# A change to a kernel

A Trainium2 kernel in raw Bass. Each change is traced through the code before it is run; then its result is given, and at the end why.

## The inputs

The reference program's inputs, by name, type and shape:

~~~text
x: float32 [64, 128, 128]
ctx_1024: float32 [64, 120, 128]
L0_attn_sink_bias: float32 []
L0_attn_Wq: float32 [128, 128]
L0_attn_bq: float32 [128]
L0_attn_Wk: float32 [32, 128]
L0_attn_bk: float32 [32]
L0_attn_Wv: float32 [32, 128]
L0_attn_bv: float32 [32]
L0_attn_Wo: float32 [128, 128]
L0_attn_bo: float32 [128]
L0_xattn_wq: float32 [128, 128]
L0_xattn_bq: float32 [128]
L0_xattn_wk: float32 [128, 128]
L0_xattn_bk: float32 [128]
L0_xattn_wv: float32 [128, 128]
L0_xattn_bv: float32 [128]
L0_xattn_wo: float32 [128, 128]
L0_xattn_bo: float32 [128]
L0_ffn_router_w: float32 [16, 128]
L0_ffn_gate_up_w: float32 [16, 128, 256]
L0_ffn_down_w: float32 [16, 128, 128]
L0_ffn_shared_gate_w: float32 [256, 128]
L0_ffn_shared_up_w: float32 [256, 128]
L0_ffn_shared_down_w: float32 [128, 256]
~~~

## The kernel

This version passes the check below. Parts that the changes do not touch are left out, as marked.

~~~python
from contextlib import ExitStack
import numpy as np
import concourse.bass as bass
from concourse import mybir
F32 = mybir.dt.float32
F16 = mybir.dt.float16
BF16 = mybir.dt.bfloat16
U32 = mybir.dt.uint32
I32 = mybir.dt.int32
ALU = mybir.AluOpType
ACT = mybir.ActivationFunctionType
AX = mybir.AxisListType
TILES, P, D = 64, 128, 128
SK = 120
H, KV, HD = 8, 2, 16
WIN = 32
XH, XD = 16, 8
E, EH = 16, 128
SH = 256
EPS = 1e-5
FP16_MIN = -65504.0
REGION = TILES * P + P
DUMMY = E * REGION
BLOCKS = (2 * TILES * P + E * (P - 1)) // P + 1
PAIRS = BLOCKS // 2
SPARE = BLOCKS - 2 * TILES
ROWS = DUMMY + SPARE * P
W = D + 1
TOKENS = TILES * P
RING = 8
GRING = 4
SKEW = {"ln1": -2, "sproj": -1, "self": 0, "ln2": 0, "xproj": 1, "cross": 2, "xout": 3, "ln3": 3, "ffn": 4}
FIRST_STEP, LAST_STEP = -2, TILES + 3
AHEAD = 4
CONSTANTS = 14
EARLY = 6
LOOP_FROM, LOOP_TO = 5, TILES - 2
PACKS = {
    "first": (("ident", P), ("small", 64), ("bq", 1), ("bk", 1), ("xbq", 1), ("xbk", 1), ("sink", 1), ("bv", KV * HD), ("bo", D), ("wq", P), ("wk", P), ("wv", KV * HD)),
    "second": (("wo", D), ("xbv", D), ("xbo", D), ("xwq", D), ("xwk", D), ("xwv", D), ("xwo", D), ("router", E)),
    "third": (("shared", 2 * SH), ("shared_down", 2 * D)),
}
def constants():
    p = np.arange(P)
    band = (p[None, :] <= p[:, None]) & (p[None, :] > p[:, None] - WIN)
    small = np.zeros((P, 64), np.float32)
    small[:, 0:2] = 2 * p[:, None] + np.arange(2)
    small[:, 42] = np.where(p < TILES, p * P, 2 * TOKENS)
    small[:, 38:42] = (p[:, None] % 64 // HD) == np.arange(4)
    small[:, 2:6] = (p[:, None] % 32 // XD) == np.arange(4)
    small[:, 6:22] = np.arange(E)
    small[:, 22:38] = np.arange(E) * REGION
    return {
        "c_band": np.concatenate([np.eye(P), np.where(band, 0.0, FP16_MIN)], 1).astype(np.float16),
        "c_tri": np.concatenate([p[:, None] < p[None, :], np.ones((P, P))], 1).astype(np.float16),
        "small": small, "ident": np.eye(P, dtype=np.float32),
        "c_dest": (2 * (np.arange(TILES)[None, :, None] * P + p[:, None, None]) + np.arange(2)).astype(np.uint32),
        "c_fill": np.concatenate([np.zeros(((E + SPARE) * P, D)), 2 * TOKENS + np.arange((E + SPARE) * P)[:, None]], 1).astype(np.uint32),
    }
def decoder_program(nc, A, out):
    sent = nc.dram_tensor("sent_rows", [ROWS, W], F32, kind="Internal").ap()
    made = nc.dram_tensor("made_rows", [2 * TOKENS + (E + SPARE) * P, D], F32, kind="Internal").ap()
    with ExitStack() as ctx:
        def sb(name, shape, dt=F32):
            return ctx.enter_context(nc.sbuf_tensor(name, shape, dt))
        def sem(name):
            return ctx.enter_context(nc.semaphore(name))
        X = sb("X", [P, TILES, D])
        ctx_now = sb("ctx_now", [SK, D])
        packs_sb = {name: sb("pack_" + name, [P, sum(n for _, n in parts)]) for name, parts in PACKS.items()}
# ... lines 71 to 76 left out
        w_sq, w_sk, w_sv, w_so, w_xq, w_xk, w_xv, w_xo = (part[n] for n in "wq wk wv wo xwq xwk xwv xwo".split())
        w_router, w_shared, ident, small = part["router"], part["shared"], part["ident"], part["small"]
        w_sdown = part["shared_down"].rearrange("p (c d) -> p c d", c=2)
        b_q, b_k, bx_q, bx_k, sink, b_v, b_o, bx_v, bx_o = (part[n] for n in "bq bk xbq xbk sink bv bo xbv xbo".split())
        b_q4 = sb("b_q4", [P, 1])
        w_up = sb("w_up", [P, E, 2 * EH])
        w_down = sb("w_down", [P, E, D])
        band = sb("band", [P, 2, P], F16); tri = sb("tri", [P, 2, P], F16)
        half_s, half_x, iota_e, base0 = small[:, 38:42], small[:, 2:6], small[:, 6:22], small[:, 22:38]
        block_no, step_no = small[:, 0:2], small[:, 42:43]
        minus_half = sb("minus_half", [P, 1])
        dest = sb("dest", [P, TILES, 2], U32)
        bk_half = sb("bk_half", [P, 4]); bxk_half = sb("bxk_half", [P, 4]); minus_sink = sb("minus_sink", [P, 1])
        ones_s = sb("ones_s", [P, 2, 32]); ones_x = sb("ones_x", [P, 4, 32])
        stats = {n: sb(f"stats_{n}", [P, 6]) for n in ("ln1", "ln2", "ln3")}
        mv = {n: sb(f"mv_{n}", [P, 2]) for n in ("ln1", "ln2", "ln3")}
        var = {n: sb(f"var_{n}", [P, 1]) for n in ("ln1", "ln2", "ln3")}
        rstd = {n: sb(f"rstd_{n}", [P, 1]) for n in ("ln1", "ln2", "ln3")}
        xn = {n: sb(f"xn_{n}", [P, D]) for n in ("ln1", "ln2", "ln3")}
        shift = {n: sb(f"shift_{n}", [P, 1]) for n in ("ln1", "ln2", "ln3")}
        rows_sent = sb("rows_sent", [P, 2, W])
        xT_s = sb("xT_s", [P, P]); q_s = sb("q_s", [P, P]); k_s = sb("k_s", [P, 4, P])
        v_s = sb("v_s", [P, KV, 2, 32])
        rowmax = sb("rowmax", [P, H]); nmax_s = sb("nmax_s", [P, H]); esink = sb("esink", [P, H, HD]); z_s = sb("z_s", [P, H, P]); e_s = sb("e_s", [P, H, P])
        rden_s = sb("rden_s", [P, P]); oT_s = sb("oT_s", [P, P]); xb_s = sb("xb_s", [P, D])
        xcT = sb("xcT", [P, P + SK]); q_x = sb("q_x", [P, P]); k_x = sb("k_x", [P, 4, SK])
        v_x = sb("v_x", [P, 4, 4, 32])
        max_x = sb("max_x", [P, XH]); z_x = sb("z_x", [P, XH, SK]); e_x = sb("e_x", [P, XH, P])
        rden_x = sb("rden_x", [P, P]); oT_x = sb("oT_x", [P, P]); xb_x = sb("xb_x", [P, D])
        xT_f = sb("xT_f", [P, P]); th_f = sb("th_f", [P, SH]); g_f = sb("g_f", [P, SH]); h_f = sb("h_f", [P, SH]); hT_f = sb("hT_f", [P, 2, P])
# ... lines 107 to 109 left out
        GATE = sb("GATE", [P, TILES, 2])
# ... lines 111 to 118 left out
        PS = ctx.enter_context(nc.psum_tensor("PS", [P, 8, 512], F32))
        SC = [PS[:, 0:2, :], PS[:, 2:4, :]]
        TR = [PS[:, 4, :], PS[:, 5, :]]
        M0, M1, M2, M3 = (PS[:, b, :] for b in (6, 7, 2, 3))
# ... lines 123 to 131 left out
        S = {n: sem(n) for n in names}
# ... lines 133 to 140 left out
        def entry(row, j):
            return table[0:1, row, j:j + 1] if isinstance(j, int) else table[0:1, row, bass.ds(j, 1)]
        def steps_of(eng, body):
            for i in range(FIRST_STEP, LOOP_FROM):
                body(i)
            with eng.Fori(LOOP_FROM, LOOP_TO) as i:
                body(i)
            for i in range(LOOP_TO, LAST_STEP + 1):
                body(i)
        def runs(stage, i):
            return not isinstance(i, int) or 0 <= i - SKEW[stage] < TILES
        def done(stage, i):
            n = i - SKEW[stage] + 1
            return max(0, min(TILES, n)) if isinstance(i, int) else n
        def before(stage, i):
            return done(stage, i - 1)
        def wait(eng, name, n, per=1):
            if isinstance(n, int) and n <= 0:
                return
            eng.wait_ge(S[name], n * per if per != 1 else n)
        def tile(buf, stage, i):
            t = i - SKEW[stage]
            return buf[:, t, :] if isinstance(t, int) else buf[:, bass.ds(t, 1), :].rearrange("p a d -> p (a d)")
        def passed(eng):
            eng.sem_inc(S["passed"], 1)
        def met(eng):
            eng.wait_ge(S["s_const"], CONSTANTS)
        def wait_part(eng, name, n, parts, c):
            eng.wait_ge(S[name], n * parts - (parts - 1 - c))
        def pairs_of(eng, body):
            for j in range(2 * RING):
                body(j, j % RING)
            with eng.Fori(2, PAIRS // RING) as r:
                for u in range(RING):
                    body(r * RING + u, u)
            for j in range(PAIRS, PAIRS + 3):
                body(j, j % RING)
        def own_block(v):
            a = v[0:SK]
            return bass.AP(tensor=a.tensor, offset=a.offset, ap=[[4 * 4 * 32, SK], [4 * 32, 4], [32 + XD, 4], [1, XD]])
        def fill_tail(eng, e):
            r = eng.value_load(tail[0:1, e:e + 1], min_val=0, max_val=DUMMY - P)
            eng.dma_start(sent[bass.ds(r, P), :], A["c_fill"][e * P:(e + 1) * P, :].bitcast(F32)).then_inc(S[f"tail{e // 2}"], 16)
        block = ctx.enter_context(nc.Block())
        @block.sync
        def _(sp):
            for dst, src in ((packs_sb["first"], A["first"]), (packs_sb["second"], A["second"])):
                sp.dma_start(dst[:], src).then_inc(S["w_early"], 16)
            for t in range(AHEAD):
                sp.dma_start(X[:, t, :], A["x"][t, :, :]).then_inc(S["x_in"], 16)
                sp.wait_ge(S["x_in"], t * 16 + 16)
            for dst, src in ((w_up, A["gate_up"].rearrange("e p n -> p e n")), (w_down, A["down"].rearrange("e p n -> p e n"))):
                sp.dma_start(dst[:], src).then_inc(S["w_late"], 16)
            sp.dma_start(ctx_now[:], A["ctx"][0, :, :]).then_inc(S["ctx_in"], 16)
            with sp.Fori(1, TILES - AHEAD + 1) as t:
                sp.dma_start(X[:, bass.ds(t + (AHEAD - 1), 1), :], A["x"][bass.ds(t + (AHEAD - 1), 1), :, :].rearrange("a p d -> p a d")).then_inc(S["x_in"], 16)
                sp.wait_ge(S["x_T_ps"], t)
                sp.dma_start(ctx_now[:], A["ctx"][bass.ds(t, 1), :, :].rearrange("a p d -> p (a d)")).then_inc(S["ctx_in"], 16)
                sp.wait_ge(S["x_in"], t * 16 + AHEAD * 16)
                passed(sp)
            for t in range(TILES - AHEAD + 1, TILES):
                sp.wait_ge(S["x_T_ps"], t)
                sp.dma_start(ctx_now[:], A["ctx"][t, :, :]).then_inc(S["ctx_in"], 16)
            for b in range(SPARE):
                sp.dma_start(sent[DUMMY + b * P:DUMMY + (b + 1) * P, :], A["c_fill"][(E + b) * P:(E + b + 1) * P, :].bitcast(F32)).then_inc(S["zeroed"], 16)
            sp.wait_ge(S["zeroed"], 16 * SPARE)
            sp.wait_ge(S["t_tail"], 1)
            for e in range(0, E // 2, 2):
                fill_tail(sp, e)
            sp.wait_ge(S["f_sent"], 32 * TILES)
            sp.wait_ge(S["t_table"], 1)
            def load(j, u):
                for a in range(2):
                    r = sp.value_load(entry(a, j), min_val=0, max_val=ROWS - P)
                    sp.dma_start(rows_in[:, u, a, :], sent[bass.ds(r, P), :]).then_inc(S[f"e_in{u}"], 16)
            for j in range(RING):
                if j < E // 2:
                    sp.wait_ge(S[f"tail{j}"], 32)
                load(j, j)
                if E // 2 + 2 * j < E:
                    fill_tail(sp, E // 2 + 2 * j)
            with sp.Fori(1, PAIRS // RING) as r:
                for u in range(RING):
                    sp.wait_ge(S[f"e_out{u}"], r * 32)
                    load(r * RING + u, u)
            for u in range(RING):
                sp.wait_ge(S[f"e_out{u}"], 32 * (PAIRS // RING))
            def fetch(n, u):
                src = made[n * 4 * P:(n + 1) * 4 * P, :] if isinstance(n, int) else made[bass.ds(n * (4 * P), 4 * P), :]
                sp.dma_start(back[:, u, :, :, :].rearrange("p t s d -> p t (s d)"), src.rearrange("(t p s) d -> p t (s d)", t=2, s=2)).then_inc(S[f"g_back{u}"], 16)
            for n in range(GRING):
                fetch(n, n)
            with sp.Fori(1, TILES // 2 // GRING) as r:
                for u in range(GRING):
                    sp.wait_ge(S["g_done"], r * (2 * GRING) + (2 * u + 2 - 2 * GRING))
                    fetch(r * GRING + u, u)
        @block.tensor
        def _(pe):
            pe.wait_ge(S["w_early"], 16 * EARLY)
            pe.wait_ge(S["w_half"], 1)
            def step(i):
                n_sp, n_s, n_xp, n_x, n_xo, n_f = (done(s, i) for s in ("sproj", "self", "xproj", "cross", "xout", "ffn"))
                b_sp, b_s, b_xp, b_x, b_xo, b_f = (before(s, i) for s in ("sproj", "self", "xproj", "cross", "xout", "ffn"))
                def read(*readers):
                    for name, n, per in readers[:1] if not isinstance(i, int) else readers:
                        wait(pe, name, n, per)
                def cross_scores(half):
                    for b in range(2):
                        g = 2 * half + b
                        mm = pe.matmul(SC[1 - half][:, b, 0:4 * SK], q_x[32 * g:32 * g + 32, :],
                                       k_x[32 * g:32 * g + 32, :, :].rearrange("p h k -> p (h k)"),
                                       start=True, stop=True, tile_position=(32 * g, 0))
                    mm.then_inc(S["x_sc"], 1)
                def cross_transposes(c):
                    wait_part(pe, "x_z", n_x, 2, c // 2)
                    if c < 2:
                        wait_part(pe, "s_e", n_s, 2, c) if runs("self", i) else wait(pe, "s_e", n_s, 2)
                        if isinstance(i, int):
                            wait(pe, "x_e", b_x, 4)
                    else:
                        wait_part(pe, "x_e", n_x, 4, c - 2)
                    for j in range(4):
                        mm = pe.transpose(TR[c % 2][0:SK, j * P:(j + 1) * P], z_x[:, 4 * c + j, :], ident[:])
                    mm.then_inc(S["x_tr"], 1)
                if runs("self", i):
                    wait(pe, "s_q", n_s)
                    wait(pe, "s_k", n_s)
                    read(("x_z", b_x, 2), ("s_z", b_s, 1))
                    for b in range(2):
                        pe.matmul(SC[0][:, b, :].rearrange("p (h k) -> p h k", k=P), band[:, 0, :],
                                  band[:, 1:2, :].to_broadcast([P, 4, P]), start=True, stop=False)
                        mm = pe.matmul(SC[0][:, b, :], q_s[64 * b:64 * b + 64, :], k_s[64 * b:64 * b + 64, :, :].rearrange("p h k -> p (h k)"),
                                       start=False, stop=True, tile_position=(64 * b, 0))
                    mm.then_inc(S["s_sc"], 1)
                if runs("ffn", i):
                    wait(pe, "ln3_x", n_f)
                    read(("s_done", b_s, 1), ("x_done", b_xo, 1), ("f_logit", b_f, 1))
                    pe.transpose(M0[:, 0:P], xn["ln3"][:], ident[:]).then_inc(S["f_xT_ps"], 1)
                if runs("cross", i):
                    wait(pe, "x_q", n_x)
# ... lines 281 to 284 left out
                if runs("ffn", i):
                    wait(pe, "f_xT", n_f)
                    pe.matmul(M0[:, 0:E], xT_f[:], w_router[:], start=True, stop=True).then_inc(S["f_lg_ps"], 1)
                    read(("f_done", b_f, 1))
                    pe.matmul(M1[:, :], xT_f[:], w_shared[:], start=True, stop=True).then_inc(S["f_gu_ps"], 1)
                if runs("xout", i):
                    wait(pe, "x_e", n_xo, 4)
                    wait(pe, "x_v", n_xo)
                    read(("f_logit", n_f, 1), ("s_done", b_s, 1), ("x_done", b_xo, 1))
                    for part, of in ((0, lambda g, hl: v_x[0:SK, g, hl, :]), (1, lambda g, hl: ones_x[0:SK, hl, :])):
                        for hl in range(4):
                            for g in range(4):
                                mm = pe.matmul(M0[32 * g:32 * g + 32, part * P:(part + 1) * P], of(g, hl), e_x[0:SK, 4 * g + hl, :],
                                               start=(hl == 0), stop=(hl == 3), tile_position=(0, 32 * g))
                    mm.then_inc(S["x_pv"], 1)
                if runs("cross", i):
                    read(("s_z", n_s, 1), ("x_z", b_x, 2))
                    cross_scores(1)
                if runs("self", i):
                    wait(pe, "s_z", n_s)
                    read(("x_e", b_x, 4), ("s_e", b_s, 2))
                    for c in range(2):
                        for j in range(4):
                            mm = pe.transpose(TR[c][:, j * P:(j + 1) * P], z_s[:, 4 * c + j, :], ident[:])
                        mm.then_inc(S["s_tr"], 1)
                if runs("cross", i):
                    wait_part(pe, "x_z", n_x, 2, 0)
                    pe.matmul(M3[0:SK, 0:P], xcT[:, P:P + SK], w_xv[:], start=True, stop=True).then_inc(S["x_v_ps"], 1)
                if runs("xproj", i):
                    wait(pe, "ln2_x", n_xp)
                    wait(pe, "ctx_in", n_xp, 16)
# ... lines 316 to 318 left out
                    pe.transpose(M2[:, 0:P], xn["ln2"][:], ident[:])
                    pe.transpose(M2[:, P:P + SK], ctx_now[:], ident[0:SK, 0:SK]).then_inc(S["x_T_ps"], 1)
                if runs("sproj", i):
                    wait(pe, "ln1_x", n_sp)
                    if isinstance(i, int):
                        wait(pe, "x_k", b_xp)
                        wait(pe, "s_k", b_sp)
                    pe.transpose(M2[:, 256:256 + P], xn["ln1"][:], ident[:]).then_inc(S["s_xT_ps"], 1)
                if runs("xout", i):
                    wait(pe, "x_oT", n_xo)
                    pe.matmul(M0[:, 0:D], oT_x[:], w_xo[:], start=True, stop=True).then_inc(S["x_out_ps"], 1)
                if runs("ffn", i):
                    wait(pe, "f_h", n_f)
                    for c in range(2):
                        mm = pe.transpose(M1[:, c * P:(c + 1) * P], h_f[:, c * P:(c + 1) * P], ident[:])
                    mm.then_inc(S["f_hT_ps"], 1)
                if runs("cross", i):
                    cross_transposes(0)
                    cross_transposes(1)
                if runs("xproj", i):
                    wait(pe, "x_T", n_xp)
                    wait(pe, "s_xT", n_sp)
                    pe.matmul(M2[:, 0:P], w_xq[:], xcT[:, 0:P], start=True, stop=True)
                    pe.matmul(M2[:, P:P + SK], w_xk[:], xcT[:, P:P + SK], start=True, stop=True).then_inc(S["x_qk_ps"], 1)
                if runs("sproj", i):
                    wait(pe, "s_xT", n_sp)
                    wait(pe, "x_T", n_xp)
                    pe.matmul(M2[:, 248:376], w_sq[:], xT_s[:], start=True, stop=True)
                    pe.matmul(M2[:, 376:504], w_sk[:], xT_s[:], start=True, stop=True).then_inc(S["s_qk_ps"], 1)
                if runs("ffn", i):
                    wait(pe, "f_hots", n_f)
                    read(("x_v", n_x, 1), ("s_v", n_s, 1), ("f_base", b_f, 1))
                    pe.matmul(M3[:, 0:E], tri[:, 0, :], hots[:], start=True, stop=True)
                    pe.matmul(M3[:, E:2 * E], tri[:, 1, :], hots[:], start=True, stop=True).then_inc(S["f_rank_ps"], 1)
                if runs("self", i):
                    wait(pe, "s_e", n_s, 2)
                    wait(pe, "s_esink", n_s)
                    wait(pe, "s_v", n_s)
                    read(("x_done", n_xo, 1), ("s_done", b_s, 1), ("f_logit", n_f, 1))
                    for hl in range(2):
                        for g in range(4):
                            pe.matmul(M0[32 * g:32 * g + 32, 0:P], v_s[:, g // 2, hl, :], e_s[:, 2 * g + hl, :],
                                      start=(hl == 0), stop=(hl == 1), tile_position=(0, 32 * g))
                    pe.matmul(M0[:, P:2 * P], esink[:].rearrange("p h d -> p (h d)"), ident[:],
                              start=True, stop=False)
                    for hl in range(2):
                        for g in range(4):
                            mm = pe.matmul(M0[32 * g:32 * g + 32, P:2 * P], ones_s[:, hl, :], e_s[:, 2 * g + hl, :],
                                           start=False, stop=(hl == 1), tile_position=(0, 32 * g))
                    mm.then_inc(S["s_pv"], 1)
                if runs("ffn", i):
                    wait(pe, "f_hT", n_f)
                    pe.matmul(M1[:, 0:D], hT_f[:, 0, :], w_sdown[:, 0, :], start=True, stop=False)
                    pe.matmul(M1[:, 0:D], hT_f[:, 1, :], w_sdown[:, 1, :], start=False, stop=True).then_inc(S["f_dn_ps"], 1)
                if runs("cross", i):
                    cross_transposes(2)
                    cross_transposes(3)
                if runs("sproj", i):
                    read(("f_base", n_f, 1), ("x_v", n_x, 1), ("s_v", b_sp, 1))
                    pe.matmul(M3[:, 0:KV * HD], xT_s[:], w_sv[:], start=True, stop=True).then_inc(S["s_v_ps"], 1)
                if runs("self", i):
                    wait(pe, "s_oT", n_s)
                    pe.matmul(M0[:, 0:D], oT_s[:], w_so[:], start=True, stop=True).then_inc(S["s_out_ps"], 1)
            steps_of(pe, step)
            pe.wait_ge(S["t_full"], 1)
            pe.matmul(M3[:, 0:E], tri[:, 1, :], full[:], start=True, stop=True).then_inc(S["t_blocks"], 1)
            pe.wait_ge(S["t_offsets"], 1)
            for r in range(3):
                mm = pe.transpose(M2[0:1, r * PAIRS:(r + 1) * PAIRS], off_f[0:PAIRS, r:r + 1], ident[0:PAIRS, 0:PAIRS])
            mm.then_inc(S["t_rows"], 1)
            XT, HT = PS[:, 0, :], PS[:, 1, :]
            Y = [PS[:, 4, :], PS[:, 7, :]]
            GU = [PS[:, 5, :], PS[:, 6, :]]
# ... lines 392 to 398 left out
            def look_up(j, u, ago):
                if isinstance(j, int) and not 0 <= j + ago < PAIRS:
                    return
                if u + ago not in expert_at:
                    both = pe.value_load(entry(2, j + ago), min_val=0, max_val=E * E - 1)
                    expert_at[u + ago] = [both % E, both // E]
            def pair(j, u):
# ... lines 406 to 420 left out
                if not static or 0 <= j < PAIRS:
# ... lines 422 to 428 left out
                    for a in range(2):
                        mm = pe.transpose(XT[:, a * P:(a + 1) * P], rows_in[:, u, a, 0:D], ident[:])
                    mm.then_inc(S["e_xT_ps"], 1)
                if not static or 0 <= j - 3 < PAIRS:
                    pe.wait_ge(S["e_hT"], j - 2)
                    if not static or j - 4 > 0:
                        pe.wait_ge(S["e_y"], j - 4)
                    for a in range(2):
                        mm = pe.matmul(Y[(u - 3) % 2][:, a * D:(a + 1) * D], hT_e[:, a, :], w_down[:].rearrange("p e n -> p (e n)")[:, bass.ds(expert_at[u - 3][a] * D, D)],
                                       start=True, stop=True)
                    mm.then_inc(S["e_y_ps"], 1)
                if not static or 0 <= j - 2 < PAIRS:
                    pe.wait_ge(S["e_h"], j - 1)
                    if not static or j - 2 > 0:
                        pe.wait_ge(S["e_hT"], j - 2)
                    for a in range(2):
                        mm = pe.transpose(HT[:, a * P:(a + 1) * P], h_e[:, (u - 2) % 2, a, :], ident[:])
                    mm.then_inc(S["e_hT_ps"], 1)
            pairs_of(pe, pair)
        @block.scalar
        def _(act):
            for dst, src in ((band, A["c_band"].rearrange("p (a b) -> p a b", a=2)), (packs_sb["third"], A["third"]),
                             (tri, A["c_tri"].rearrange("p (a b) -> p a b", a=2)), (dest, A["c_dest"])):
                act.dma_start(dst[:], src).then_inc(S["w_early"], 16)
            act.wait_ge(S["w_early"], 16 * EARLY)
            nc.scalar.mul(b_q4[:], b_q, 1.0 / HD ** 0.5).then_inc(S["b_ready"], 1)
            nc.scalar.mul(bk_half[:], half_s, b_k).then_inc(S["b_ready"], 1)
            nc.scalar.mul(bxk_half[:], half_x, bx_k).then_inc(S["b_ready"], 1)
            act.wait_ge(S["b_ready"], 3)
            def step(i):
                n_sp, n_s, n_xp, n_x, n_f = (done(s, i) for s in ("sproj", "self", "xproj", "cross", "ffn"))
                b_f = before("ffn", i)
                def normed(ln, ago, *waits):
                    wait(act, ln + "_shift", done(ln, i - ago))
                    for name, n, per in waits:
                        wait(act, name, n, per)
                    nc.scalar.activation(xn[ln][:, 0:D], tile(X, ln, i - ago), ACT.Identity, bias=shift[ln][:], scale=rstd[ln][:]).then_inc(S[ln + "_x"], 1)
                def cross_exp(c):
                    wait_part(act, "x_tr", n_x, 4, c)
                    nc.scalar.activation(e_x[0:SK, 4 * c:4 * c + 4, :], TR[c % 2][0:SK, :].rearrange("p (h q) -> p h q", q=P),
                                         ACT.Exp, scale=1.0 / XD ** 0.5).then_inc(S["x_e"], 1)
                if runs("ffn", i):
                    wait(act, "f_xT_ps", n_f)
                    wait(act, "f_gu_ps", b_f)
                    nc.scalar.copy(xT_f[:], M0[:, 0:P]).then_inc(S["f_xT"], 1)
                if runs("self", i):
                    wait(act, "s_max", n_s)
                    wait(act, "s_tr", before("self", i), 2)
                    for h in range(H):
                        z = nc.scalar.activation(z_s[:, h, :], SC[0][:, h // 4, (h % 4) * P:(h % 4 + 1) * P], ACT.Identity, bias=nmax_s[:, h:h + 1])
                    z.then_inc(S["s_z"], 1)
                if runs("ffn", i):
                    wait(act, "f_gu_ps", n_f)
                    wait(act, "f_g", b_f)
                    nc.scalar.activation(th_f[:], M1[:, 0:SH], ACT.Tanh, scale=0.5).then_inc(S["f_th"], 1)
                if runs("xproj", i):
                    normed("ln2", 1, ("x_T_ps", before("xproj", i), 1))
                if runs("self", i):
                    wait(act, "s_pv", before("self", i))
                    nc.scalar.activation(esink[:], nmax_s[:].rearrange("p (h a) -> p h a", a=1).to_broadcast([P, H, HD]), ACT.Exp, bias=sink).then_inc(S["s_esink"], 1)
                if runs("ffn", i):
                    wait(act, "f_top", n_f)
                    nc.scalar.activation(tile(GATE, "ffn", i), top[:, 0:2], ACT.Tanh, scale=0.5).then_inc(S["f_gate"], 1)
                if runs("self", i):
                    for c in range(2):
                        wait_part(act, "s_tr", n_s, 2, c)
                        nc.scalar.activation(e_s[:, 4 * c:4 * c + 4, :], TR[c].rearrange("p (h q) -> p h q", q=P), ACT.Exp).then_inc(S["s_e"], 1)
                if runs("xproj", i):
                    wait(act, "x_T_ps", n_xp)
                    wait(act, "s_xT_ps", n_sp)
                    wait(act, "x_v_ps", n_x)
                    nc.scalar.copy(xcT[:], M2[:, 0:P + SK]).then_inc(S["x_T"], 1)
                if runs("sproj", i):
                    wait(act, "s_xT_ps", n_sp)
                    wait(act, "x_T_ps", n_xp)
                    wait(act, "s_v_ps", before("sproj", i))
                    nc.scalar.copy(xT_s[:], M2[:, 256:256 + P]).then_inc(S["s_xT"], 1)
                if runs("ffn", i):
                    wait(act, "f_hT_ps", n_f)
                    wait(act, "f_dn_ps", b_f)
                    nc.scalar.copy(hT_f[:].rearrange("p c q -> p (c q)"), M1[:, 0:2 * P]).then_inc(S["f_hT"], 1)
                if runs("cross", i):
                    wait(act, "x_pv", before("cross", i))
                    cross_exp(0)
                    cross_exp(1)
                if runs("sproj", i):
                    wait(act, "s_qk_ps", n_sp)
                    wait(act, "x_qk_ps", n_xp)
                    wait(act, "s_sc", n_s)
                    nc.scalar.activation(q_s[:], M2[:, 248:376], ACT.Identity, bias=b_q4[:], scale=1.0 / HD ** 0.5).then_inc(S["s_q"], 1)
                    for h in range(4):
                        k = nc.scalar.activation(k_s[:, h, :], M2[:, 376:504], ACT.Identity, bias=bk_half[:, h:h + 1], scale=half_s[:, h:h + 1])
                    k.then_inc(S["s_k"], 1)
                if runs("xproj", i):
                    wait(act, "x_qk_ps", n_xp)
                    wait(act, "s_qk_ps", n_sp)
                    wait(act, "x_sc", n_x, 2)
                    nc.scalar.activation(q_x[:], M2[:, 0:P], ACT.Identity, bias=bx_q).then_inc(S["x_q"], 1)
                    for h in range(4):
                        k = nc.scalar.activation(k_x[:, h, :], M2[:, P:P + SK], ACT.Identity, bias=bxk_half[:, h:h + 1], scale=half_x[:, h:h + 1])
# ... lines 529 to 537 left out
            XT, HT = PS[:, 0, :], PS[:, 1, :]
            GU = [PS[:, 5, :], PS[:, 6, :]]
# ... lines 540 to 542 left out
            def pair(j, u):
# ... lines 544 to 554 left out
                if not static or 0 <= j - 2 < PAIRS:
                    act.wait_ge(S["e_hT_ps"], j - 1)
                    if not static or j - 2 > 0:
                        act.wait_ge(S["e_y_ps"], j - 2)
                    nc.scalar.copy(hT_e[:].rearrange("p a q -> p (a q)"), HT[:, 0:2 * P]).then_inc(S["e_hT"], 1)
            pairs_of(act, pair)
            with act.Fori(0, TILES // 2) as n:
# ... lines 562 to 565 left out
        def _(dve):
            nc.vector.memset(minus_half[:], -0.5).then_inc(S["s_const"], 1)
            nc.vector.memset(v_s[:], 0.0).then_inc(S["s_const"], 1)
            nc.vector.memset(v_x[:], 0.0).then_inc(S["s_const"], 1)
            nc.vector.memset(ones_s[:], 0.0).then_inc(S["s_const"], 1)
            nc.vector.memset(ones_x[:], 0.0).then_inc(S["s_const"], 1)
            nc.vector.memset(ends[:], 0.0).then_inc(S["s_const"], 1)
            dve.wait_ge(S["s_const"], 6)
            for hl in range(2):
                nc.vector.memset(ones_s[:, hl, hl * HD:(hl + 1) * HD], 1.0).then_inc(S["s_const"], 1)
            for hl in range(4):
                nc.vector.memset(ones_x[:, hl, hl * XD:(hl + 1) * XD], 1.0).then_inc(S["s_const"], 1)
            dve.wait_ge(S["w_early"], 16 * EARLY)
            nc.vector.tensor_copy(base[:], base0).then_inc(S["s_const"], 1)
            nc.vector.tensor_scalar(minus_sink[:], sink, -1.0, None, ALU.mult).then_inc(S["s_const"], 1)
            dve.wait_ge(S["s_const"], CONSTANTS)
            def statistics(ln, i, *waits):
                met(dve)
                for name, n, per in waits:
                    wait(dve, name, n, per)
                wait(dve, ln + "_mv", before(ln, i))
                nc.vector.bn_stats(stats[ln][:], tile(X, ln, i)).then_inc(S[ln + "_stats"], 1)
            def aggregate(ln, i):
                met(dve)
                wait(dve, ln + "_stats", done(ln, i))
                wait(dve, ln + "_x", before(ln, i))
                nc.vector.bn_aggr(mv[ln][:], stats[ln][:]).then_inc(S[ln + "_mv"], 1)
            def step(i):
                n_s, n_x, n_xo, n_f = (done(s, i) for s in ("self", "cross", "xout", "ffn"))
                b_f = before("ffn", i)
                def cross_max(half):
                    wait_part(dve, "x_sc", n_x, 2, half)
                    nc.vector.tensor_reduce(max_x[:, 8 * half:8 * half + 8], SC[1 - half][:, :, 0:4 * SK].rearrange("p b (h k) -> p b h k", k=SK),
                                            AX.X, ALU.max).then_inc(S["x_max"], 1)
                def cross_less(half):
                    part = slice(8 * half, 8 * half + 8)
                    wait_part(dve, "x_max", n_x, 2, half)
                    wait(dve, "x_tr", before("cross", i), 4)
                    nc.vector.tensor_tensor(z_x[:, part, :].rearrange("p (b h) k -> p b h k", b=2),
                                            SC[1 - half][:, :, 0:4 * SK].rearrange("p b (h k) -> p b h k", k=SK),
                                            max_x[:, part].rearrange("p (b h a) -> p b h a", b=2, a=1).to_broadcast([P, 2, 4, SK]),
                                            ALU.subtract).then_inc(S["x_z"], 1)
                if runs("self", i):
                    wait(dve, "s_sc", n_s)
                    wait(dve, "s_max", before("self", i))
                    nc.vector.tensor_reduce(rowmax[:], SC[0].rearrange("p b (h k) -> p (b h) k", k=P), AX.X, ALU.max, negate=True).then_inc(S["s_rowmax"], 1)
                    wait(dve, "s_rowmax", n_s)
                    wait(dve, "s_z", before("self", i))
                    wait(dve, "s_esink", before("self", i))
                    nc.vector.tensor_scalar(nmax_s[:], rowmax[:], minus_sink[:], None, ALU.min).then_inc(S["s_max"], 1)
                if runs("ffn", i):
                    wait(dve, "f_lg_ps", n_f)
                    wait(dve, "f_topi", b_f)
                    nc.vector.tensor_copy(logit[:], M0[:, 0:E]).then_inc(S["f_logit"], 1)
                if runs("cross", i):
                    cross_max(0)
                if runs("cross", i):
                    cross_less(0)
                if runs("ffn", i):
                    met(dve)
                    wait(dve, "f_logit", n_f)
                    wait(dve, "f_gate", b_f)
                    nc.vector.max(top[:], logit[:]).then_inc(S["f_top"], 1)
                    wait(dve, "f_th", n_f)
                    nc.vector.scalar_tensor_tensor(out=g_f[:], in0=th_f[:], scalar=1.0, in1=M1[:, 0:SH], op0=ALU.add, op1=ALU.mult).then_inc(S["f_g"], 1)
                    met(dve)
                    wait(dve, "f_top", n_f)
# ... lines 633 to 681 left out
                if runs("ffn", i):
                    nc.vector.tensor_tensor(picked[:], hot[:], place[:].rearrange("p (a e) -> p a e", a=1).to_broadcast([P, 2, E]),
                                            ALU.mult).then_inc(S["f_pick"], 1)
                    wait(dve, "f_pick", n_f)
                    nc.vector.tensor_reduce(row_f[:], picked[:], AX.X, ALU.add).then_inc(S["f_rowf"], 1)
                    wait(dve, "f_rowf", n_f)
                    wait(dve, "f_sent", b_f, 32)
                    nc.vector.tensor_copy(row_i[:], row_f[:]).then_inc(S["f_row"], 1)
                if runs("self", i):
                    wait(dve, "s_pv", n_s)
                    wait(dve, "s_oT", before("self", i))
                    nc.vector.reciprocal(rden_s[:], M0[:, P:2 * P]).then_inc(S["s_rden"], 1)
                    wait(dve, "s_rden", n_s)
                    wait(dve, "s_out_ps", before("self", i))
                    nc.vector.tensor_tensor(oT_s[:], M0[:, 0:P], rden_s[:], ALU.mult).then_inc(S["s_oT"], 1)
                if runs("ffn", i):
                    wait(dve, "f_dn_ps", n_f)
                    nc.vector.tensor_tensor(tile(X, "ffn", i), M1[:, 0:D], tile(X, "ffn", i), ALU.add).then_inc(S["f_done"], 1)
                if runs("sproj", i):
                    wait(dve, "s_v_ps", done("sproj", i))
                    wait(dve, "s_pv", n_s)
                    for hl in range(2):
                        v = nc.vector.tensor_tensor(v_s[:, :, hl, hl * HD:(hl + 1) * HD], M3[:, 0:KV * HD].rearrange("p (h d) -> p h d", h=KV),
                                                    b_v[:].rearrange("p (h d) -> p h d", h=KV), ALU.add)
                    v.then_inc(S["s_v"], 1)
                if runs("self", i):
                    wait(dve, "s_out_ps", n_s)
                    wait(dve, "s_xb", n_s)
                    nc.vector.tensor_tensor(tile(X, "self", i), M0[:, 0:D], xb_s[:], ALU.add).then_inc(S["s_done"], 1)
                if runs("ln2", i):
                    statistics("ln2", i, ("s_done", n_s, 1))
# ... lines 713 to 715 left out
            def link(ins):
                chain[0] += 1
                ins.then_inc(S["t_step"], 1)
                dve.wait_ge(S["t_step"], chain[0])
# ... lines 720 to 744 left out
            Y = [PS[:, 4, :], PS[:, 7, :]]
            GU = [PS[:, 5, :], PS[:, 6, :]]
# ... lines 747 to 788 left out
            def root(ln, i):
                n, last = done(ln, i), before(ln, i)
                wait(pool, ln + "_mv", n)
                wait(pool, ln + "_rstd", last)
                passed(pool)
                nc.gpsimd.tensor_scalar(var[ln][:], mv[ln][:, 1:2], EPS, 1.0, ALU.add, ALU.mult).then_inc(S[ln + "_var"], 1)
                wait(pool, ln + "_x", last)
                wait(pool, ln + "_var", n)
                nc.gpsimd.tensor_tensor(rstd[ln][:], var[ln][:], minus_half[:], ALU.pow).then_inc(S[ln + "_rstd"], 1)
                wait(pool, ln + "_rstd", n)
                passed(pool)
                nc.gpsimd.tensor_scalar(shift[ln][:], mv[ln][:, 0:1], -1.0, rstd[ln][:], ALU.mult, ALU.mult).then_inc(S[ln + "_shift"], 1)
# ... lines 801 to 838 left out
def kernel(**inputs):
# ... lines 840 to 842 left out
    rows = lambda b: np.tile(b[None, :], (P, 1))
# ... lines 844 to 862 left out
    aps = {n: nc.dram_tensor(n, v.shape, mybir.dt.from_np(v.dtype), kind="ExternalInput").ap() for n, v in arrays.items()}
    out = nc.dram_tensor("out", [TILES, P, D], F32, kind="ExternalOutput").ap()
# ... lines 865 to 868 left out
~~~

## The check

Each version is built for the chip and then run in the instruction-level simulator with its race detector on. The run must end, and the outputs must be finite and agree with the reference within bounds. A version can fail by a data race, a semaphore race, a deadlock, NaN or inf, wrong values, a read of memory that it has not written, or a refusal by the build. The simulator fills memory that was never written with NaN and refuses most reads of bytes that still belong to an earlier tile.

## Change 1, to the kernel above

~~~diff
--- before.py
+++ after.py
@@ -32,7 +32,7 @@
 SKEW = {"ln1": -2, "sproj": -1, "self": 0, "ln2": 0, "xproj": 1, "cross": 2, "xout": 3, "ln3": 3, "ffn": 4}
 FIRST_STEP, LAST_STEP = -2, TILES + 3
 AHEAD = 4
-CONSTANTS = 14
+CONSTANTS = 16
 EARLY = 6
 LOOP_FROM, LOOP_TO = 5, TILES - 2
 PACKS = {
@@ -42,7 +42,8 @@
 }
 def constants():
     p = np.arange(P)
-    band = (p[None, :] <= p[:, None]) & (p[None, :] > p[:, None] - WIN)
+    r = np.arange(2 * WIN)
+    band = (r[None, :] <= p[:, None] % WIN + WIN) & (r[None, :] > p[:, None] % WIN) & (r[None, :] + (p[:, None] // WIN - 1) * WIN >= 0)
     small = np.zeros((P, 64), np.float32)
     small[:, 0:2] = 2 * p[:, None] + np.arange(2)
     small[:, 42] = np.where(p < TILES, p * P, 2 * TOKENS)
@@ -81,13 +82,13 @@
         b_q4 = sb("b_q4", [P, 1])
         w_up = sb("w_up", [P, E, 2 * EH])
         w_down = sb("w_down", [P, E, D])
-        band = sb("band", [P, 2, P], F16); tri = sb("tri", [P, 2, P], F16)
+        band = sb("band", [P, P + 2 * WIN], F16); tri = sb("tri", [P, 2, P], F16)
         half_s, half_x, iota_e, base0 = small[:, 38:42], small[:, 2:6], small[:, 6:22], small[:, 22:38]
         block_no, step_no = small[:, 0:2], small[:, 42:43]
         minus_half = sb("minus_half", [P, 1])
         dest = sb("dest", [P, TILES, 2], U32)
         bk_half = sb("bk_half", [P, 4]); bxk_half = sb("bxk_half", [P, 4]); minus_sink = sb("minus_sink", [P, 1])
-        ones_s = sb("ones_s", [P, 2, 32]); ones_x = sb("ones_x", [P, 4, 32])
+        ones_s = sb("ones_s", [P, 32]); ones_x = sb("ones_x", [P, 4, 32])
         stats = {n: sb(f"stats_{n}", [P, 6]) for n in ("ln1", "ln2", "ln3")}
         mv = {n: sb(f"mv_{n}", [P, 2]) for n in ("ln1", "ln2", "ln3")}
         var = {n: sb(f"var_{n}", [P, 1]) for n in ("ln1", "ln2", "ln3")}
@@ -95,9 +96,9 @@
         xn = {n: sb(f"xn_{n}", [P, D]) for n in ("ln1", "ln2", "ln3")}
         shift = {n: sb(f"shift_{n}", [P, 1]) for n in ("ln1", "ln2", "ln3")}
         rows_sent = sb("rows_sent", [P, 2, W])
-        xT_s = sb("xT_s", [P, P]); q_s = sb("q_s", [P, P]); k_s = sb("k_s", [P, 4, P])
-        v_s = sb("v_s", [P, KV, 2, 32])
-        rowmax = sb("rowmax", [P, H]); nmax_s = sb("nmax_s", [P, H]); esink = sb("esink", [P, H, HD]); z_s = sb("z_s", [P, H, P]); e_s = sb("e_s", [P, H, P])
+        xT_s = sb("xT_s", [P, WIN + P]); q_s = sb("q_s", [P, P]); k_s = sb("k_s", [P, 4, WIN + P])
+        v_s = sb("v_s", [P, P // WIN, KV, 32])
+        rowmax = sb("rowmax", [P, H]); nmax_s = sb("nmax_s", [P, H]); esink = sb("esink", [P, H, HD]); z_s = sb("z_s", [P, H, 2 * WIN]); e_s = sb("e_s", [P, H // 2, P])
         rden_s = sb("rden_s", [P, P]); oT_s = sb("oT_s", [P, P]); xb_s = sb("xb_s", [P, D])
         xcT = sb("xcT", [P, P + SK]); q_x = sb("q_x", [P, P]); k_x = sb("k_x", [P, 4, SK])
         v_x = sb("v_x", [P, 4, 4, 32])
@@ -254,9 +255,7 @@
                 def cross_transposes(c):
                     wait_part(pe, "x_z", n_x, 2, c // 2)
                     if c < 2:
-                        wait_part(pe, "s_e", n_s, 2, c) if runs("self", i) else wait(pe, "s_e", n_s, 2)
-                        if isinstance(i, int):
-                            wait(pe, "x_e", b_x, 4)
+                        read(*((("s_e", n_s, 1),) if c == 1 else ()), ("x_e", b_x, 4))
                     else:
                         wait_part(pe, "x_e", n_x, 4, c - 2)
                     for j in range(4):
@@ -266,11 +265,12 @@
                     wait(pe, "s_q", n_s)
                     wait(pe, "s_k", n_s)
                     read(("x_z", b_x, 2), ("s_z", b_s, 1))
-                    for b in range(2):
-                        pe.matmul(SC[0][:, b, :].rearrange("p (h k) -> p h k", k=P), band[:, 0, :],
-                                  band[:, 1:2, :].to_broadcast([P, 4, P]), start=True, stop=False)
-                        mm = pe.matmul(SC[0][:, b, :], q_s[64 * b:64 * b + 64, :], k_s[64 * b:64 * b + 64, :, :].rearrange("p h k -> p (h k)"),
-                                       start=False, stop=True, tile_position=(64 * b, 0))
+                    scores = SC[0][:, 0, :].rearrange("p (h k) -> p h k", k=2 * WIN)
+                    pe.matmul(scores, band[:, 0:P], band[:, P:].rearrange("p (a k) -> p a k", a=1).to_broadcast([P, H, 2 * WIN]), start=True, stop=False)
+                    for kv in range(KV):
+                        for b in range(0, P, WIN):
+                            mm = pe.matmul(scores[b:b + WIN, 4 * kv:4 * kv + 4, :], q_s[64 * kv:64 * kv + 64, b:b + WIN],
+                                           k_s[64 * kv:64 * kv + 64, :, b:b + 2 * WIN], start=False, stop=(kv == 1), tile_position=(64 * kv, b))
                     mm.then_inc(S["s_sc"], 1)
                 if runs("ffn", i):
                     wait(pe, "ln3_x", n_f)
@@ -302,11 +302,10 @@
                     cross_scores(1)
                 if runs("self", i):
                     wait(pe, "s_z", n_s)
-                    read(("x_e", b_x, 4), ("s_e", b_s, 2))
-                    for c in range(2):
-                        for j in range(4):
-                            mm = pe.transpose(TR[c][:, j * P:(j + 1) * P], z_s[:, 4 * c + j, :], ident[:])
-                        mm.then_inc(S["s_tr"], 1)
+                    read(("x_e", b_x, 4), ("s_e", b_s, 1))
+                    for g in range(H // 2):
+                        mm = pe.transpose(TR[1][:, g * P:(g + 1) * P], z_s[:, 2 * g:2 * g + 2, :].rearrange("p h k -> p (h k)"), ident[:])
+                    mm.then_inc(S["s_tr"], 1)
                 if runs("cross", i):
                     wait_part(pe, "x_z", n_x, 2, 0)
                     pe.matmul(M3[0:SK, 0:P], xcT[:, P:P + SK], w_xv[:], start=True, stop=True).then_inc(S["x_v_ps"], 1)
@@ -343,28 +342,27 @@
                 if runs("sproj", i):
                     wait(pe, "s_xT", n_sp)
                     wait(pe, "x_T", n_xp)
-                    pe.matmul(M2[:, 248:376], w_sq[:], xT_s[:], start=True, stop=True)
-                    pe.matmul(M2[:, 376:504], w_sk[:], xT_s[:], start=True, stop=True).then_inc(S["s_qk_ps"], 1)
+                    pe.matmul(M2[:, 248:376], w_sq[:], xT_s[:, WIN:], start=True, stop=True)
+                    pe.matmul(M2[:, 376:504], w_sk[:], xT_s[:, WIN:], start=True, stop=True).then_inc(S["s_qk_ps"], 1)
                 if runs("ffn", i):
                     wait(pe, "f_hots", n_f)
                     read(("x_v", n_x, 1), ("s_v", n_s, 1), ("f_base", b_f, 1))
                     pe.matmul(M3[:, 0:E], tri[:, 0, :], hots[:], start=True, stop=True)
                     pe.matmul(M3[:, E:2 * E], tri[:, 1, :], hots[:], start=True, stop=True).then_inc(S["f_rank_ps"], 1)
                 if runs("self", i):
-                    wait(pe, "s_e", n_s, 2)
+                    wait(pe, "s_e", n_s)
                     wait(pe, "s_esink", n_s)
                     wait(pe, "s_v", n_s)
                     read(("x_done", n_xo, 1), ("s_done", b_s, 1), ("f_logit", n_f, 1))
-                    for hl in range(2):
+                    for b in range(P // WIN):
                         for g in range(4):
-                            pe.matmul(M0[32 * g:32 * g + 32, 0:P], v_s[:, g // 2, hl, :], e_s[:, 2 * g + hl, :],
-                                      start=(hl == 0), stop=(hl == 1), tile_position=(0, 32 * g))
+                            pe.matmul(M0[32 * g:32 * g + 32, b * WIN:(b + 1) * WIN], v_s[:, b, g // 2, :], e_s[:, g, b * WIN:(b + 1) * WIN],
+                                      start=True, stop=True, tile_position=(0, 32 * g))
                     pe.matmul(M0[:, P:2 * P], esink[:].rearrange("p h d -> p (h d)"), ident[:],
                               start=True, stop=False)
-                    for hl in range(2):
-                        for g in range(4):
-                            mm = pe.matmul(M0[32 * g:32 * g + 32, P:2 * P], ones_s[:, hl, :], e_s[:, 2 * g + hl, :],
-                                           start=False, stop=(hl == 1), tile_position=(0, 32 * g))
+                    for g in range(4):
+                        mm = pe.matmul(M0[32 * g:32 * g + 32, P:2 * P], ones_s[:], e_s[:, g, :],
+                                       start=False, stop=True, tile_position=(0, 32 * g))
                     mm.then_inc(S["s_pv"], 1)
                 if runs("ffn", i):
                     wait(pe, "f_hT", n_f)
@@ -375,7 +373,11 @@
                     cross_transposes(3)
                 if runs("sproj", i):
                     read(("f_base", n_f, 1), ("x_v", n_x, 1), ("s_v", b_sp, 1))
-                    pe.matmul(M3[:, 0:KV * HD], xT_s[:], w_sv[:], start=True, stop=True).then_inc(S["s_v_ps"], 1)
+                    for b in range(P // WIN):
+                        for hl in range(2):
+                            mm = pe.matmul(M3[64 * hl:64 * hl + 64, b * KV * HD:(b + 1) * KV * HD], xT_s[:, b * WIN:(b + 2) * WIN], w_sv[:],
+                                           start=True, stop=True, tile_position=(0, 64 * hl))
+                    mm.then_inc(S["s_v_ps"], 1)
                 if runs("self", i):
                     wait(pe, "s_oT", n_s)
                     pe.matmul(M0[:, 0:D], oT_s[:], w_so[:], start=True, stop=True).then_inc(S["s_out_ps"], 1)
@@ -447,7 +449,7 @@
             pairs_of(pe, pair)
         @block.scalar
         def _(act):
-            for dst, src in ((band, A["c_band"].rearrange("p (a b) -> p a b", a=2)), (packs_sb["third"], A["third"]),
+            for dst, src in ((band, A["c_band"]), (packs_sb["third"], A["third"]),
                              (tri, A["c_tri"].rearrange("p (a b) -> p a b", a=2)), (dest, A["c_dest"])):
                 act.dma_start(dst[:], src).then_inc(S["w_early"], 16)
             act.wait_ge(S["w_early"], 16 * EARLY)
@@ -471,12 +473,6 @@
                     wait(act, "f_xT_ps", n_f)
                     wait(act, "f_gu_ps", b_f)
                     nc.scalar.copy(xT_f[:], M0[:, 0:P]).then_inc(S["f_xT"], 1)
-                if runs("self", i):
-                    wait(act, "s_max", n_s)
-                    wait(act, "s_tr", before("self", i), 2)
-                    for h in range(H):
-                        z = nc.scalar.activation(z_s[:, h, :], SC[0][:, h // 4, (h % 4) * P:(h % 4 + 1) * P], ACT.Identity, bias=nmax_s[:, h:h + 1])
-                    z.then_inc(S["s_z"], 1)
                 if runs("ffn", i):
                     wait(act, "f_gu_ps", n_f)
                     wait(act, "f_g", b_f)
@@ -484,15 +480,15 @@
                 if runs("xproj", i):
                     normed("ln2", 1, ("x_T_ps", before("xproj", i), 1))
                 if runs("self", i):
+                    wait(act, "s_max", n_s)
                     wait(act, "s_pv", before("self", i))
                     nc.scalar.activation(esink[:], nmax_s[:].rearrange("p (h a) -> p h a", a=1).to_broadcast([P, H, HD]), ACT.Exp, bias=sink).then_inc(S["s_esink"], 1)
                 if runs("ffn", i):
                     wait(act, "f_top", n_f)
                     nc.scalar.activation(tile(GATE, "ffn", i), top[:, 0:2], ACT.Tanh, scale=0.5).then_inc(S["f_gate"], 1)
                 if runs("self", i):
-                    for c in range(2):
-                        wait_part(act, "s_tr", n_s, 2, c)
-                        nc.scalar.activation(e_s[:, 4 * c:4 * c + 4, :], TR[c].rearrange("p (h q) -> p h q", q=P), ACT.Exp).then_inc(S["s_e"], 1)
+                    wait(act, "s_tr", n_s)
+                    nc.scalar.activation(e_s[:], TR[1].rearrange("p (g q) -> p g q", q=P), ACT.Exp).then_inc(S["s_e"], 1)
                 if runs("xproj", i):
                     wait(act, "x_T_ps", n_xp)
                     wait(act, "s_xT_ps", n_sp)
@@ -502,7 +498,7 @@
                     wait(act, "s_xT_ps", n_sp)
                     wait(act, "x_T_ps", n_xp)
                     wait(act, "s_v_ps", before("sproj", i))
-                    nc.scalar.copy(xT_s[:], M2[:, 256:256 + P]).then_inc(S["s_xT"], 1)
+                    nc.scalar.copy(xT_s[:, WIN:], M2[:, 256:256 + P]).then_inc(S["s_xT"], 1)
                 if runs("ffn", i):
                     wait(act, "f_hT_ps", n_f)
                     wait(act, "f_dn_ps", b_f)
@@ -517,7 +513,7 @@
                     wait(act, "s_sc", n_s)
                     nc.scalar.activation(q_s[:], M2[:, 248:376], ACT.Identity, bias=b_q4[:], scale=1.0 / HD ** 0.5).then_inc(S["s_q"], 1)
                     for h in range(4):
-                        k = nc.scalar.activation(k_s[:, h, :], M2[:, 376:504], ACT.Identity, bias=bk_half[:, h:h + 1], scale=half_s[:, h:h + 1])
+                        k = nc.scalar.activation(k_s[:, h, WIN:], M2[:, 376:504], ACT.Identity, bias=bk_half[:, h:h + 1], scale=half_s[:, h:h + 1])
                     k.then_inc(S["s_k"], 1)
                 if runs("xproj", i):
                     wait(act, "x_qk_ps", n_xp)
@@ -570,9 +566,11 @@
             nc.vector.memset(ones_s[:], 0.0).then_inc(S["s_const"], 1)
             nc.vector.memset(ones_x[:], 0.0).then_inc(S["s_const"], 1)
             nc.vector.memset(ends[:], 0.0).then_inc(S["s_const"], 1)
-            dve.wait_ge(S["s_const"], 6)
+            nc.vector.memset(k_s[:], 0.0).then_inc(S["s_const"], 1)
+            nc.vector.memset(xT_s[:], 0.0).then_inc(S["s_const"], 1)
+            dve.wait_ge(S["s_const"], 8)
             for hl in range(2):
-                nc.vector.memset(ones_s[:, hl, hl * HD:(hl + 1) * HD], 1.0).then_inc(S["s_const"], 1)
+                nc.vector.memset(ones_s[64 * hl:64 * hl + 64, hl * HD:(hl + 1) * HD], 1.0).then_inc(S["s_const"], 1)
             for hl in range(4):
                 nc.vector.memset(ones_x[:, hl, hl * XD:(hl + 1) * XD], 1.0).then_inc(S["s_const"], 1)
             dve.wait_ge(S["w_early"], 16 * EARLY)
@@ -608,11 +606,15 @@
                 if runs("self", i):
                     wait(dve, "s_sc", n_s)
                     wait(dve, "s_max", before("self", i))
-                    nc.vector.tensor_reduce(rowmax[:], SC[0].rearrange("p b (h k) -> p (b h) k", k=P), AX.X, ALU.max, negate=True).then_inc(S["s_rowmax"], 1)
+                    nc.vector.tensor_reduce(rowmax[:], SC[0][:, 0, :].rearrange("p (h k) -> p h k", k=2 * WIN), AX.X, ALU.max, negate=True).then_inc(S["s_rowmax"], 1)
                     wait(dve, "s_rowmax", n_s)
                     wait(dve, "s_z", before("self", i))
                     wait(dve, "s_esink", before("self", i))
                     nc.vector.tensor_scalar(nmax_s[:], rowmax[:], minus_sink[:], None, ALU.min).then_inc(S["s_max"], 1)
+                    wait(dve, "s_max", n_s)
+                    wait(dve, "s_tr", before("self", i))
+                    nc.vector.tensor_tensor(z_s[:], SC[0][:, 0, :].rearrange("p (h k) -> p h k", k=2 * WIN),
+                                            nmax_s[:].rearrange("p (h a) -> p h a", a=1).to_broadcast([P, H, 2 * WIN]), ALU.add).then_inc(S["s_z"], 1)
                 if runs("ffn", i):
                     wait(dve, "f_lg_ps", n_f)
                     wait(dve, "f_topi", b_f)
@@ -701,8 +703,9 @@
                     wait(dve, "s_v_ps", done("sproj", i))
                     wait(dve, "s_pv", n_s)
                     for hl in range(2):
-                        v = nc.vector.tensor_tensor(v_s[:, :, hl, hl * HD:(hl + 1) * HD], M3[:, 0:KV * HD].rearrange("p (h d) -> p h d", h=KV),
-                                                    b_v[:].rearrange("p (h d) -> p h d", h=KV), ALU.add)
+                        rows = slice(64 * hl, 64 * hl + 64)
+                        v = nc.vector.tensor_tensor(v_s[rows, :, :, hl * HD:(hl + 1) * HD], M3[rows, 0:P].rearrange("p (b h d) -> p b h d", h=KV, d=HD),
+                                                    b_v[rows, :].rearrange("p (a h d) -> p a h d", a=1, h=KV).to_broadcast([64, P // WIN, KV, HD]), ALU.add)
                     v.then_inc(S["s_v"], 1)
                 if runs("self", i):
                     wait(dve, "s_out_ps", n_s)
~~~

### Trace

1. The hunks, in order.
- `CONSTANTS` 14 to 16.
- `band` mask becomes [128, 64]; `c_band` is [128, 192].
- SBUF `band` [P, 192], `ones_s` [P, 32].
- `xT_s` [P, 160], `k_s` [P, 4, 160], `v_s` [P, 4, 2, 32], `z_s` [P, 8, 64], `e_s` [P, 4, 128].
- PE `cross_transposes`: waits for c < 2 go through `read`.
- PE scores: one band matmul and 8 tiled matmuls, all into `SC[0][:, 0, :]`, bank 0.
- PE self transposes: 4 into `TR[1]` (bank 5), one `s_tr` per step.
- PE q/k projections read `xT_s[:, WIN:]`.
- PE PV and denominator matmuls in M0 (bank 6); `s_e` counted once.
- PE v projection: 8 matmuls into M3 (bank 3).
- ACT: plain band DMA; z block removed with waits `s_max`, `s_tr`; `s_max` wait before `esink`; one Exp; writes to `xT_s[:, WIN:]`, `k_s[:, h, WIN:]`.
- DVE: two new memsets, wait for 8; `ones_s` by partition halves; `rowmax` on bank 0; new `tensor_tensor` into `z_s` with `s_z`; `v_s` by halves.

2. Does `s_const` reach 16? 8 memsets, 2 for `ones_s`, 4 for `ones_x`, 2 more: 16. The middle wait for 8 matches.

3. Are the new memsets ordered before other engines touch `k_s` and `xT_s`? ACT writes `xT_s[:, WIN:]` at i = -1 after `wait(act, "s_xT_ps", 1)`. That comes from the PE transpose behind `ln1_x`, behind `ln1_shift`, behind `ln1_mv`, whose `aggregate` begins with `met(dve)`, a wait for 16. The chain closes it. The pad columns 0:32 are written only by the memsets, so the b = 0 reads see zeros, not NaN.

4. Scores: the band matmul writes 8 × 64 = 512 columns of bank 0 with `start=True`, setting the bits on all four quadrants. For kv = 0, b = 0: output partitions 0:32, columns 0:256, `q_s[0:64, 0:32]`, `k_s[0:64, :, 0:64]`, tile (0, 0). For kv = 0, b = 96: partitions 96:128, `k_s` columns 96:160, tile (0, 96). For kv = 1, b = 0: partitions 0:32, columns 256:512, `q_s[64:128, 0:32]`, tile (64, 0). For kv = 1, b = 96: tile (64, 96). Shapes fit, and tile positions equal the start partitions. Each element gets band plus one product.

5. Do two row tiles write one bank × quadrant? In the old code the row tile `64 * b` wrote `SC[0][:, b, :]`, so row tiles 0 and 64 used banks 0 and 1. `cross_scores` likewise gives `SC[1 - half][:, b, ...]` a bank per consecutive row tile. Now `scores = SC[0][:, 0, :]` is bank 0 for both kv. Tile (0, b) and tile (64, b) both write bank 0, quadrant b/32, 256 columns each. The eight matmuls are issued back to back, with no wait between kv = 0 and kv = 1; only the last increments `s_sc`. The Trainium skill, "PSUM — Partial Sum Buffer", states that different row tiles cannot access one PSUM bank at the same time, that software must synchronise them, and that two such writes to one bank × quadrant raise the collision error. Disjoint columns do not help. The Trainium skill, "TensorE: Matmul & The Clock Gate", says matmuls start and end in program order, but that matmuls on different tiles run concurrently, starting a few ns apart. So tile (64, 0) starts while tile (0, 0) may still be writing quadrant 0. Nothing printed separates them. This is a PSUM bank conflict, first at i = 0, `n_s` = 1, and on every self step after.

6. `z_s` on DVE: it reads `nmax_s` after `wait(dve, "s_max", n_s)`, which covers the same-engine read. It overwrites `z_s` after `s_tr` ≥ `before("self", i)`: 0 at i = 0, 30 at i = 30, 63 at i = 63, one increment per step. The bank 0 read follows `s_sc`. The next band matmul: inside the loop `read` keeps only `("x_z", b_x, 2)`. At i = 30 that is 2 × 28 = 56, met by `cross_less(1)` of step 29. That call lies in left-out lines, but PE waited for `s_z` ≥ 30 in step 29 before its transposes, which closes the overwrite anyway. Operands: one PSUM input, one SBUF input, fp32; legal.

7. `cross_scores(1)` into banks 0 and 1 runs behind `read(("s_z", n_s, 1), ...)`, first reader kept: 31 at i = 30. Both DVE reads of bank 0 have then completed.

8. TR banks. Self transposes into bank 5 wait `x_e` ≥ 4 × `b_x`. ACT's Exp waits `s_tr` ≥ `n_s`. `cross_transposes(1)` has `("s_e", n_s, 1)` first, so it is kept in the loop. `cross_transposes(0)` waits `("x_e", b_x, 4)` for bank 4. At i = 64, 65 both readers are waited, `s_e` ≥ 64, reachable. Is `e_s` overwritten under the previous PV? ACT passes `wait(act, "s_pv", before("self", i))` earlier in the same step. `s_e` is waited once per step everywhere printed.

9. The removed ACT block took `s_max` and `s_tr` waits along; `s_max` returns before `esink`, and `s_tr` moved to DVE with `z_s`. Its ACT neighbours read M0 and M1 under their own waits.

10. Values. Query p = b + p', column r is padded column b + r, token b + r − 32. The mask keeps r ≤ p' + 32, r > p', token ≥ 0: the old window. Transposing `z_s[:, 2g:2g+2, :]` puts head hl on partitions 64·hl + r. M3 rows 64·hl + r, columns 32·b hold V for `xT_s` columns 32b..32b+64, largest 160. `v_s[rows, b, kv, hl*16:...]` takes them; other halves stay zero. PV output partition 32g + 16·hl + d matches the old layout. The repeated `start=True` in M0 clears bits only, each region written once. The `esink` matmul restarts the bank for columns 128:256, and `ones_s` accumulates there. Masked pad rows carry `b_v` times exp ≈ 0. No value fault.

11. The M0 and M3 matmuls use row tile 0 with different column tiles, which the first cited page allows in one bank. `v_s` DVE op: M3 in PSUM and one SBUF input at partition 64, with `b_v` replicated if built by `rows`; that line is left out. The PE waits `f_base`, and DVE waits `s_v_ps`, `s_pv`, are unchanged.

12. Partly left out: `kernel`, `pair`, `step`; any use of `s_e`, `s_tr` or `s_z` there is not assumed. SBUF shrinks overall: `z_s` and `e_s` lose 2048 bytes each per partition.

13. Weighing: counts close, pads are zeroed, values trace correctly, and no printed operand is illegal. The one open fault is step 5: row tiles 0 and 64 writing bank 0 in the same quadrants without a semaphore, met at the first self step. The forecast is a data race in the form of a PSUM bank conflict.

Verdict before the run: it fails with a data race (chance of passing: 30 in 100).

### Result

The version failed with a data race.

~~~text
PsumBankConflict: PSUM bank conflict (core 0): PE WRITE(PS) and the earlier PE WRITE(PS) both use PSUM bank 0, partitions 0-31, and nothing orders them: the earlier instruction is PE instruction #13 and engine PE is only synchronized with PE instructions through #3. PSUM collision: two Tensor Engine matmuls from different row tiles (stationary operands at SBUF partitions 0 and 64, tiling mode 64x32) write the same PSUM bank quadrant (partitions 0-31 and 0-31) without ordering. The PE array runs different row tiles of one tiling mode concurrently; on trn2 this is NRT error 1004 (PSUM_COLLISION) at 4 or more fp32 columns per matmul and silently wrong sums at 1-2 columns.
Prior Instruction I-891 :  PE Matmult out=[dt.float32@PS_set:[[4096, 32], [1, 256]]] in=[dt.float32@k_s_set:[[640, 64], [160, 4], [1, 64]], dt.float32@q_s_set:[[128, 64], [1, 32]]] start_tensor_calc=False stop_tensor_calc=False tile_size=(64, 32) tile_position=(0, 0) 
Current Instruction I-895 :  PE Matmult out=[dt.float32@PS_set+256:[[4096, 32], [1, 256]]] in=[dt.float32@k_s_set+40960:[[640, 64], [160, 4], [1, 64]], dt.float32@q_s_set+8192:[[128, 64], [1, 32]]] start_tensor_calc=False stop_tensor_calc=True tile_size=(64, 32) tile_position=(64, 0) 
~~~

## Trying a fix

Step 5 found this fault. Instruction I-891 is its tile (0, 0) write, I-895 its tile (64, 0) write at `PS_set+256`; both name bank 0, partitions 0-31. A repair must give each `kv` its own bank, bands and DVE reads included, because `SC[0]` already owns bank 1.

~~~diff
--- before.py
+++ after.py
@@ -266,10 +266,10 @@
                     wait(pe, "s_k", n_s)
                     read(("x_z", b_x, 2), ("s_z", b_s, 1))
-                    scores = SC[0][:, 0, :].rearrange("p (h k) -> p h k", k=2 * WIN)
-                    pe.matmul(scores, band[:, 0:P], band[:, P:].rearrange("p (a k) -> p a k", a=1).to_broadcast([P, H, 2 * WIN]), start=True, stop=False)
                     for kv in range(KV):
+                        scores = SC[0][:, kv, 0:8 * WIN].rearrange("p (h k) -> p h k", k=2 * WIN)
+                        pe.matmul(scores, band[:, 0:P], band[:, P:].rearrange("p (a k) -> p a k", a=1).to_broadcast([P, 4, 2 * WIN]), start=True, stop=False)
                         for b in range(0, P, WIN):
-                            mm = pe.matmul(scores[b:b + WIN, 4 * kv:4 * kv + 4, :], q_s[64 * kv:64 * kv + 64, b:b + WIN],
-                                           k_s[64 * kv:64 * kv + 64, :, b:b + 2 * WIN], start=False, stop=(kv == 1), tile_position=(64 * kv, b))
+                            mm = pe.matmul(scores[b:b + WIN, :, :], q_s[64 * kv:64 * kv + 64, b:b + WIN],
+                                           k_s[64 * kv:64 * kv + 64, :, b:b + 2 * WIN], start=False, stop=True, tile_position=(64 * kv, b))
                     mm.then_inc(S["s_sc"], 1)
                 if runs("ffn", i):
@@ -607,5 +607,5 @@
                     wait(dve, "s_sc", n_s)
                     wait(dve, "s_max", before("self", i))
-                    nc.vector.tensor_reduce(rowmax[:], SC[0][:, 0, :].rearrange("p (h k) -> p h k", k=2 * WIN), AX.X, ALU.max, negate=True).then_inc(S["s_rowmax"], 1)
+                    nc.vector.tensor_reduce(rowmax[:], SC[0][:, :, 0:8 * WIN].rearrange("p b (h k) -> p b h k", k=2 * WIN), AX.X, ALU.max, negate=True).then_inc(S["s_rowmax"], 1)
                     wait(dve, "s_rowmax", n_s)
                     wait(dve, "s_z", before("self", i))
@@ -614,6 +614,6 @@
                     wait(dve, "s_max", n_s)
                     wait(dve, "s_tr", before("self", i))
-                    nc.vector.tensor_tensor(z_s[:], SC[0][:, 0, :].rearrange("p (h k) -> p h k", k=2 * WIN),
-                                            nmax_s[:].rearrange("p (h a) -> p h a", a=1).to_broadcast([P, H, 2 * WIN]), ALU.add).then_inc(S["s_z"], 1)
+                    nc.vector.tensor_tensor(z_s[:].rearrange("p (b h) k -> p b h k", b=2), SC[0][:, :, 0:8 * WIN].rearrange("p b (h k) -> p b h k", k=2 * WIN),
+                                            nmax_s[:].rearrange("p (b h a) -> p b h a", b=2, a=1).to_broadcast([P, 2, 4, 2 * WIN]), ALU.add).then_inc(S["s_z"], 1)
                 if runs("ffn", i):
                     wait(dve, "f_lg_ps", n_f)
~~~

Row tile 0 now writes only bank 0 and row tile 64 only bank 1. Each bank's band matmul opens its own group. Head order is unchanged, and `rowmax` and `z_s` read 256 columns of each bank in the form that `cross_max` and `cross_less` already use. The waits on `x_z` and `s_z` cover both banks, and no count moves. The remaining risk is a later fault that the first one hid in the new value or transpose paths. Chance of passing: 85 in 100.

The patched version passed the check.

The pass confirms that a bank per `kv` cures the collision in the simulator; the version was not run on a chip. The cause's "must give each `kv` its own bank" is too strong: an ordering wait would also do. The forecast's "only bank 0" and "only bank 1" hold for the tiled self scores alone: `cross_scores(1)` writes bank 0 from row tile 64. Given up are the single-bank scores and the single band matmul.

## Why change 1 failed

The rule is in the message and in the Trainium skill, "PSUM — Partial Sum Buffer", and the two agree: different row tiles of one tiling mode may not write one bank × quadrant unsynchronised. Before the change, `SC[0][:, b, :]` kept row tiles 0 and 64 in separate banks. By that page a chip is harmed too, with error 1004 from 4 fp32 columns per matmul, against 256 here (not run on a chip).

The trace in hindsight. Step 5 decided it, by comparing the old bank per row tile with the shared bank 0 and finding no wait between `kv` = 0 and `kv` = 1.

Steps 3, 6 and 11 leaned partly on left-out lines, among them the call of `aggregate`, the call of `cross_less(1)`, and the building of `b_v`. In step 6, "closes the overwrite anyway" goes too far: the wait for `s_z` covers the self reads of bank 0, while the cross scores that `cross_scores(1)` left there are covered by the wait for `x_z`. In step 8, "waited once per step" holds only for the count, which is one per step: the PE waits for `s_e` both in `cross_transposes(1)` and before the PV matmuls. The trace named no second fault, and the run of the patched version showed none. That version changes only the score matmuls (their banks, one band matmul per bank, the `stop` flag) and their two reads, so its pass bears on the rest of the change as well, in the simulator.

To carry over. When a change packs tiled matmul outputs into fewer PSUM banks, list the row of `tile_position`, the bank and the quadrant for each matmul. Two row tiles of one tiling mode must not write the same bank × quadrant unordered, even with disjoint columns: separate banks, or a wait or an explicit drain between them, cure it.
